# A change to a kernel

A Trainium2 kernel in raw Bass. Each change is traced through the code before it is run; then its result is given, and at the end why.

## The inputs

From the reference program:

~~~python
kernel_name = 'mk_macaron_d1_jaxref_r4_7bb860'
_drawn_inputs = setup_inputs
def setup_inputs(seed: int=0):
    np.random.seed(seed)
    _w = jnp.asarray
    def _L0_attn_setup():
        import jax, jax.numpy as jnp
        import numpy as np
        D_MODEL = 256
        N_HEAD = 16
        SEQ = 512
        BATCH = 2
        key = jax.random.key(seed)
        x = jax.random.normal(key, (BATCH, SEQ, D_MODEL), dtype=jnp.float32)
        return {'x': x}
    _L0_attn_in = _L0_attn_setup()
    def _L0_ffn_setup():
        import jax, jax.numpy as jnp
        import numpy as np
        BLOCK = 16
        _GRID = jnp.array([0.0, 0.5, 1.0, 1.5, 2.0, 3.0, 4.0, 6.0], dtype=jnp.float32)
        _MID = jnp.array([0.25, 0.75, 1.25, 1.75, 2.5, 3.5, 5.0], dtype=jnp.float32)
        def fp4_quant_dequant(x):
            shape = x.shape
            xb = x.reshape(shape[:-1] + (shape[-1] // BLOCK, BLOCK))
            scale = jnp.max(jnp.abs(xb), axis=-1, keepdims=True) / 6.0
            scale = jnp.maximum(scale, jnp.float32(1e-12))
            xn = xb / scale
            idx = jnp.searchsorted(_MID, jnp.abs(xn))
            q = _GRID[idx] * jnp.sign(xn) * scale
            return q.reshape(shape)
        def fp4_linear(x, w):
            xq = fp4_quant_dequant(x)
            wq = fp4_quant_dequant(w)
            return jnp.einsum('bsk,nk->bsn', xq, wq)
        key = jax.random.key(seed)
        k1, k2, k3, k4 = jax.random.split(key, 4)
        H, I = (256, 704)
        x = jax.random.normal(k1, (4, 1024, H), dtype=jnp.float32)
        w_gate = jax.random.normal(k2, (I, H), dtype=jnp.float32) * 0.02
        w_up = jax.random.normal(k3, (I, H), dtype=jnp.float32) * 0.02
        w_down = jax.random.normal(k4, (H, I), dtype=jnp.float32) * 0.02
        return {'x': x, 'w_gate': w_gate, 'w_up': w_up, 'w_down': w_down}
    _L0_ffn_in = _L0_ffn_setup()
    _d = {'L0_attn_x': _L0_attn_in['x'], 'L0_ffn_w_gate': _L0_ffn_in['w_gate'], 'L0_ffn_w_up': _L0_ffn_in['w_up'], 'L0_ffn_w_down': _L0_ffn_in['w_down']}
    _x0 = _d['L0_attn_x']
    _d['L0_attn_x'] = jax.random.normal(jax.random.fold_in(jax.random.key(seed), 1), (16, 512, 256), dtype=_x0.dtype)
    del _x0
    return _d
def setup_inputs(seed=0):
    import zlib
    import numpy as np
    out = dict(_drawn_inputs(seed))
    spreads = {}
    factors = {}
    for name, (base, spread) in spreads.items():
        noise = np.random.default_rng([zlib.crc32(name.encode()), seed]).standard_normal(out[name].shape)
        drawn = base * np.exp(spread * noise) if base else spread * noise
        out[name] = jnp.asarray(drawn.astype(out[name].dtype))
    for name, factor in factors.items():
        out[name] = (out[name] * factor).astype(out[name].dtype)
    return out
~~~

## The kernel

This version passes the check below. Parts that the changes do not touch are left out, as marked.

~~~python
from contextlib import ExitStack
import numpy as np
import concourse.bass as bass
from concourse import mybir
F32 = mybir.dt.float32
F32R = mybir.dt.float32r
BF16 = mybir.dt.bfloat16
ALU = mybir.AluOpType
ACT = mybir.ActivationFunctionType
AX_X = mybir.AxisListType.X
ds = bass.ds
P = 128
BLK = 16
MAGIC = float(2.0 ** 22)
NUDGE = 1.0 + 2.0 ** -21
TINY = 1e-12
EPS = 1e-5
def macaron_kernel(nc, x_dram, wg_dram, wu_dram, wd_dram, out_dram):
    B, S, D = x_dram.shape
    I = wg_dram.shape[0]
    NT = B * S // P
    NPAIR = NT // 2
    KD = D // P
    NI = -(-I // P)
    IR = I - (NI - 1) * P
    HALF = I // 2
    XB, HB = D // BLK, I // BLK
    assert KD == 2 and NI == 6 and IR == 64 and HALF <= 512
    HD = 16
    H = D // HD
    TPS = S // P
    GH = 4
# ... lines 33 to 41 stand in the diff
            return ctx.enter_context(nc.sbuf_tensor(name, shape, dt))
        def sem(name):
            return ctx.enter_context(nc.semaphore(name))
        duo = [ctx.enter_context(nc.psum_tensor(f"duo{i}", [P, 2, 512], F32)) for i in range(3)]
        bank = [duo[2][:, 0, :], duo[2][:, 1, :]]
        bank += [ctx.enter_context(nc.psum_tensor(f"bank{i}", [P, 512], F32))[:, :] for i in (6, 7)]
        x = sb("x", [P, NT, D])
        gu_hi = sb("gu_hi", [P, KD, 2 * I], F32R)
        gu_lo = sb("gu_lo", [P, KD, 2 * I], F32R)
        dn_hi = sb("dn_hi", [P, NI, D], F32R)
        dn_lo = sb("dn_lo", [P, NI, D], F32R)
        xT_hi = sb("xT_hi", [P, 2, KD, P], F32R)
        xT_lo = sb("xT_lo", [P, 2, KD, P], F32R)
        hT_hi = sb("hT_hi", [P, 2, NI, P], F32R)
# ... lines 56 to 62 stand in the diff
        veps = sb("veps", [P, 4])
        rstd = sb("rstd", [P, 4])
        newton = sb("newton", [P, 4])
        ARENA = 20992
        arena = sb("arena", [P, ARENA])
        class Carve:
            def __init__(self, at=0):
                self.at = at
            def __call__(self, shape, dt=F32):
                n = int(np.prod(shape))
                words = n if dt == F32 else (n + 1) // 2
                v = arena[:, self.at:self.at + words]
                self.at += words
                assert self.at <= ARENA, self.at
                if dt != F32:
                    v = v.bitcast(dt)
                names = "abcd"[:len(shape)]
                if len(shape) > 1:
                    v = v.rearrange(f"p ({' '.join(names)}) -> p {' '.join(names)}",
                                    **{k: s for k, s in zip(names[1:], shape[1:])})
                return v
        cv = Carve()
        xh = cv([2, D])
        x_max, x_rs, x_ns = cv([2 * XB]), cv([2 * XB]), cv([2 * XB])
        x_den = cv([2 * XB])
        x_n, x_y, x_q = cv([2 * D]), cv([2 * D]), cv([2 * D])
        x_mag, x_code = cv([2 * D], BF16), cv([2 * D], BF16)
        silu = cv([2, HALF])
        h_at = cv.at
        h = cv([2, 2, I])
        h_max, h_den, h_rs, h_ns = (cv([2, HB]) for _ in range(4))
# ... lines 94 to 99 left out
        WCOLS = [GUW, GUW, DW]
        WOFF = [0, GUW, 2 * GUW]
        w_src = cv([2 * GUW + DW])
        w_max, w_den, w_rs, w_ns = (cv([GUW // BLK]) for _ in range(4))
        w_n = Carve(hq_at)([GUW])
        cv = Carve(h_at)
        w_mag, w_code = cv([GUW], BF16), cv([GUW], BF16)
        cv = Carve()
        vext = cv([2, TPS, H, 32])
        ltok = cv([2, TPS, GH, P], BF16)
        a_res = cv([TPS, GH, HD])
        LT = cv([NG, GH, S], BF16)
        RT = cv([NG, GH, S], BF16)
        prob = [cv([GH, S - kt * P]) for kt in range(TPS)]
        oT = cv([S])
        rsum = cv([TPS, GH])
        ctxo = cv([2, TPS, GH, HD])
        const_ready = sem("const_ready")
        passed = sem("passed")
        w_loaded = sem("w_loaded")
        wsem = {k: sem("w_" + k) for k in ("cleared", "max", "den", "rs", "ns", "n", "mag", "y", "code",
                                            "quant", "turned", "hi", "lo")}
        x_loaded = [sem("x_loaded0"), sem("x_loaded1")]
        stored = [sem("stored0"), sem("stored1")]
        NAMES = ("ln_bn", "ln_stats", "ln_var", "ln_pow", "ln_nt", "ln_rstd", "ln_done",
                 "x_max", "x_den", "x_rs", "x_ns", "x_norm", "x_mag", "x_y", "x_code", "x_quant",
                 "x_turned", "xT_hi", "xT_lo", "gu", "silu", "h_mul",
                 "h_max", "h_den", "h_rs", "h_ns", "h_norm", "h_mag", "h_y", "h_code", "h_quant",
# ... lines 128 to 135 stand in the diff
        def at_least(eng, s, v):
            if not (isinstance(v, int) and v <= 0):
                eng.wait_ge(s, v)
        def apart(eng):
            eng.sem_inc(passed, 1)
        def blocks(v):
            return v.rearrange("p (n b) -> p n b", b=BLK)
        def per_block(v, n):
            return v.rearrange("p (n b) -> p n b", b=1).broadcast_to([P, n, BLK])
        class Step:
            def __init__(self, j, u, first=None):
                self.j, self.u, self.s = j, u, 2 * j + u
                self.least = self.s if first is None else first
            def has(self, lag, n):
                return not isinstance(self.s, int) or 0 <= self.s - lag < n
            def half(self, k):
                return self.j + (self.u + k) // 2
        LAG = 3
        def run_steps(eng, step):
            for s in range(-1, 4):
                step(Step(s // 2, s % 2))
            with eng.Fori(2, NPAIR // 2 - 1) as j:
                for u in range(2):
                    step(Step(j, u))
            for s in range(NPAIR - 2, NPAIR + LAG):
                step(Step(s // 2, s % 2))
        def ffn_sync(sp, f):
            if f == 0:
                xs = x_dram.rearrange("b s d -> (b s) d").rearrange("(t p) d -> p t d", p=P)
                def load(j, u):
                    sp.dma_start(x[:, ds(4 * j + 2 * u, 2), :],
# ... lines 167 to 169 left out
                with sp.Fori(1, NPAIR // 2) as j:
                    for u in range(2):
                        sp.wait_ge(x_loaded[u], 16 * j)
                        apart(sp)
                        load(j, u)
            else:
                os_ = out_dram.rearrange("b s d -> (b s) d").rearrange("(t p) d -> p t d", p=P)
                def store(j, u):
                    sp.dma_start(os_[:, ds(4 * j + 2 * u, 2), :],
                                 x[:, ds(4 * j + 2 * u, 2), :]).then_inc(stored[u], 16)
                for u in range(2):
                    sp.wait_ge(ffn_sem[1]["x_added"], u + 1)
                    store(0, u)
                with sp.Fori(1, NPAIR // 2) as j:
                    for u in range(2):
                        sp.wait_ge(ffn_sem[1]["x_added"], 2 * j + u + 1)
                        apart(sp)
                        sp.wait_ge(stored[u], 16 * j)
                        apart(sp)
                        store(j, u)
                for u in range(2):
                    sp.wait_ge(stored[u], 16 * (NPAIR // 2))
        def ffn_tensor(pe, f):
            q = ffn_sem[f]
            pT, h4, h2, pY = bank[0], bank[1], bank[2], bank[3]
            def turn_h(g, t, par):
                T = 2 * g + t
                pe.wait_ge(q["h_quant"], T + 1)
                at_least(pe, q["hT_lo"], 2 * T - 1)
                for k in range(4):
                    mm = pe.transpose(h4[:, k * P:(k + 1) * P], h_q[:, par, t, k * P:(k + 1) * P], ident[:, :])
                mm.then_inc(q["h_turned"], 1)
                at_least(pe, q["hT_lo"], 2 * T)
                pe.transpose(h2[:, 0:P], h_q[:, par, t, 4 * P:5 * P], ident[:, :])
                pe.transpose(h2[0:IR, P:2 * P], h_q[:, par, t, 5 * P:I], ident[:, :]).then_inc(q["h_turned"], 1)
            def gate_up(d, u):
# ... lines 206 to 208 left out
                at_least(pe, q["h_mul"], 4 * d + u - 1)
# ... lines 210 to 219 left out
            def turn_x(a):
                pe.wait_ge(q["x_quant"], a + 1)
                at_least(pe, q["xT_lo"], a)
# ... lines 223 to 225 left out
            def down(g):
                at_least(pe, q["x_added"], g)
# ... lines 228 to 236 left out
            def step(st):
                s, par = st.s, (st.u + 1) % 2
                g = st.has(3, NPAIR)
                d = st.has(1, NPAIR)
                if g:
                    turn_h(s - 3, 0, par)
# ... lines 243 to 245 left out
                if g:
                    turn_h(s - 3, 1, par)
# ... lines 248 to 250 left out
                if st.has(0, NPAIR):
# ... lines 252 to 254 left out
            run_steps(pe, step)
        def ffn_scalar(act, f):
            q = ffn_sem[f]
            pT, h4, h2 = bank[0], bank[1], bank[2]
            def h_mag_(e, t):
                act.wait_ge(q["h_norm"], 2 * e + t + 1)
                at_least(act, q["h_code"], 2 * e + t - 1)
# ... lines 262 to 277 left out
            def x_mag_(n):
                act.wait_ge(q["x_norm"], n + 1)
                at_least(act, q["x_code"], n)
                act.activation(x_mag, x_n, ACT.Abs, scale=MAGIC).then_inc(q["x_mag"], 1)
            def step(st):
                s = st.s
                e, g, d = st.has(2, NPAIR), st.has(3, NPAIR), st.has(1, NPAIR)
# ... lines 285 to 298 left out
                if st.has(-1, NPAIR):
                    x_mag_(s + 1)
                if st.has(0, NPAIR):
                    x_hi(s)
            run_steps(act, step)
        def rstd_steps(pool, q, n, base):
            pool.wait_ge(q["ln_stats"], base + 1)
            apart(pool)
            v, r, t = veps[:, 0:n], rstd[:, 0:n], newton[:, 0:n]
            pool.tensor_scalar(v, mv[:, 0:n, 1], EPS, None, ALU.add).then_inc(q["ln_var"], 1)
            pool.wait_ge(q["ln_var"], base + 1)
            pool.tensor_tensor(r, v, neg_half[:, 0:n], ALU.pow).then_inc(q["ln_pow"], 1)
            pool.wait_ge(q["ln_pow"], base + 1)
            pool.tensor_tensor(t, r, r, ALU.mult).then_inc(q["ln_nt"], 1)
            pool.wait_ge(q["ln_nt"], 3 * base + 1)
            pool.tensor_tensor(t, t, v, ALU.mult).then_inc(q["ln_nt"], 1)
            pool.wait_ge(q["ln_nt"], 3 * base + 2)
            apart(pool)
            pool.tensor_scalar(t, t, -0.5, 1.5, ALU.mult, ALU.add).then_inc(q["ln_nt"], 1)
            pool.wait_ge(q["ln_nt"], 3 * base + 3)
            pool.tensor_tensor(r, r, t, ALU.mult).then_inc(q["ln_rstd"], 1)
        def ffn_pool(pool, f):
            q = ffn_sem[f]
            def x_quant(a):
                pool.wait_ge(q["x_code"], a + 1)
                at_least(pool, q["x_turned"], a)
                pool.tensor_tensor(blocks(x_q), blocks(x_code), per_block(x_ns, 2 * XB),
                                   ALU.mult).then_inc(q["x_quant"], 1)
            def h_quant(e, t, par):
                pool.wait_ge(q["h_code"], 2 * e + t + 1)
                at_least(pool, q["h_turned"], 4 * (e - 2) + 2 * t + 2)
                pool.tensor_tensor(blocks(h_q[:, par, t, :]), blocks(h_code[:, t, :]),
                                   per_block(h_ns[:, t, :], HB), ALU.mult).then_inc(q["h_quant"], 1)
            def x_norm(n):
                pool.wait_ge(q["x_rs"], n + 1)
                at_least(pool, q["x_quant"], n)
                apart(pool)
                pool.tensor_scalar(x_ns, x_max, -1.0 / 6.0, -TINY, ALU.mult, ALU.min).then_inc(q["x_ns"], 1)
                pool.tensor_tensor(blocks(x_n), xh.rearrange("p t (n b) -> p (t n) b", b=BLK),
                                   per_block(x_rs, 2 * XB), ALU.mult).then_inc(q["x_norm"], 1)
            def h_norm(d, t, par):
                pool.wait_ge(q["h_rs"], 2 * d + t + 1)
                at_least(pool, q["h_quant"], 2 * d + t - 1)
                apart(pool)
                pool.tensor_scalar(h_ns[:, t, :], h_max[:, t, :], -1.0 / 6.0, -TINY, ALU.mult,
                                   ALU.min).then_inc(q["h_ns"], 1)
                pool.tensor_tensor(blocks(h_n[:, t, :]), blocks(h[:, par, t, :]),
                                   per_block(h_rs[:, t, :], HB), ALU.mult).then_inc(q["h_norm"], 1)
            def step(st):
                s = st.s
                e, d, n = st.has(2, NPAIR), st.has(1, NPAIR), st.has(-1, NPAIR)
                if st.has(0, NPAIR):
# ... lines 351 to 364 left out
            run_steps(pool, step)
        def ffn_vector(dve, f):
            q = ffn_sem[f]
            pT, h4, h2, pY = bank[0], bank[1], bank[2], bank[3]
            def ln_stats(n, st):
# ... lines 370 to 375 left out
                apart(dve)
                dve.bn_aggr(mv[:, 0, :], stats[:, 0, :])
                dve.bn_aggr(mv[:, 1, :], stats[:, 1, :]).then_inc(q["ln_stats"], 1)
            def ln_apply(n):
                dve.wait_ge(q["ln_rstd"], n + 1)
                at_least(dve, q["x_norm"], n)
                for t in range(2):
                    op = dve.tensor_scalar(xh[:, t, :], x[:, ds(2 * n + t, 1), :].rearrange("p t d -> p (t d)"),
                                           mv[:, t, 0:1], rstd[:, t:t + 1], ALU.subtract, ALU.mult)
                op.then_inc(q["ln_done"], 1)
            def factors(src, mx, den, rs, key, i):
                dve.tensor_reduce(mx, src, AX_X, ALU.max, apply_absolute_value=True).then_inc(q[key + "_max"], 1)
                dve.wait_ge(q[key + "_max"], i + 1)
                dve.tensor_scalar(den, mx, NUDGE / 6.0, NUDGE * TINY, ALU.mult, ALU.max).then_inc(q[key + "_den"], 1)
                dve.wait_ge(q[key + "_den"], i + 1)
                dve.reciprocal(rs, den).then_inc(q[key + "_rs"], 1)
            def x_factors(n):
                dve.wait_ge(q["ln_done"], n + 1)
                factors(xh.rearrange("p t (n b) -> p (t n) b", b=BLK), x_max, x_den, x_rs, "x", n)
            def h_factors(d, t, par):
                dve.wait_ge(q["h_mul"], 4 * d + 2 * t + 2)
                at_least(dve, q["h_norm"], 2 * d + t - 1)
                factors(blocks(h[:, par, t, :]), h_max[:, t, :], h_den[:, t, :], h_rs[:, t, :], "h", 2 * d + t)
            def grid(mag, xn, y, code, key, i, done):
# ... lines 400 to 403 left out
                at_least(dve, q[key + "_quant"], done)
                dve.scalar_tensor_tensor(out=code, in0=mag, scalar=1.5 * MAGIC, in1=y, op0=ALU.max,
                                         op1=ALU.subtract).then_inc(q[key + "_code"], 1)
            def h_lo(g, t):
                T = 2 * g + t
                dve.wait_ge(q["hT_hi"], 2 * T + 1)
                dve.tensor_tensor(hT_lo[:, t, 0:4, :], h4[:, :].rearrange("p (k n) -> p k n", k=4),
                                  hT_hi[:, t, 0:4, :].bitcast(F32), ALU.subtract).then_inc(q["hT_lo"], 1)
                dve.wait_ge(q["hT_hi"], 2 * T + 2)
                dve.tensor_tensor(hT_lo[:, t, 4, :], h2[:, 0:P], hT_hi[:, t, 4, :].bitcast(F32), ALU.subtract)
                dve.tensor_tensor(hT_hi[IR:P, t, 5, :], h2[0:IR, P:2 * P], hT_hi[0:IR, t, 5, :].bitcast(F32),
                                  ALU.subtract).then_inc(q["hT_lo"], 1)
            def h_mul(d, u, par):
                t, c = divmod(u, 2)
                at_least(dve, q["h_norm"], 2 * (d - 2) + t + 1)
                dve.wait_ge(q["silu"], 4 * d + u + 1)
                dve.tensor_tensor(h[:, par, t, c * HALF:(c + 1) * HALF], silu[:, u % 2, :],
                                  duo[u % 2][:, 1, 0:HALF], ALU.mult).then_inc(q["h_mul"], 1)
            def x_lo(a):
                dve.wait_ge(q["xT_hi"], a + 1)
                dve.tensor_tensor(xT_lo[:, :, :, :], pT[:, :].rearrange("p (t k n) -> p t k n", t=2, k=KD),
                                  xT_hi[:, :, :, :].bitcast(F32), ALU.subtract).then_inc(q["xT_lo"], 1)
            def add_y(g):
                dve.wait_ge(q["y"], g + 1)
                xp = x[:, ds(2 * g, 2), :]
                dve.scalar_tensor_tensor(out=xp, in0=pY[:, :].rearrange("p (t d) -> p t d", t=2), scalar=0.5,
                                         in1=xp, op0=ALU.mult, op1=ALU.add).then_inc(q["x_added"], 1)
            def step(st):
                s = st.s
                par = (st.u + 1) % 2
                e, d, g = st.has(2, NPAIR), st.has(1, NPAIR), st.has(3, NPAIR)
                if st.has(-1, NPAIR):
                    ln_stats(s + 1, st)
                if st.has(0, NPAIR):
                    grid(x_mag, x_n, x_y, x_code, "x", s, s)
                if st.has(4, NPAIR):
# ... lines 440 to 444 left out
                if d:
                    h_mul(s - 1, 0, par)
                if e:
                    grid(h_mag[:, 1, :], h_n[:, 1, :], h_y[:, 1, :], h_code[:, 1, :], "h", 2 * s - 3, 2 * s - 4)
                if d:
                    h_mul(s - 1, 1, par)
                    h_factors(s - 1, 0, par)
                if g:
                    h_lo(s - 3, 1)
                if st.has(-1, NPAIR):
                    ln_apply(s + 1)
                    x_factors(s + 1)
                if d:
                    h_mul(s - 1, 2, par)
                    h_mul(s - 1, 3, par)
                    h_factors(s - 1, 1, par)
                if st.has(0, NPAIR):
                    x_lo(s)
            run_steps(dve, step)
            add_y(NPAIR - 1)
        class Grp:
            def __init__(self, j, c):
                self.j, self.c, self.G = j, c, 8 * j + c
            def has(self, k):
                return not isinstance(self.G, int) or 0 <= self.G + k < NGRP
            def seq(self, k):
                m = (self.c + k) // 4
                return 2 * self.j + m, m % 2
        def run_groups(eng, step):
            for c in (-3, -2, -1):
                step(Grp(0, c))
            for c in range(8):
                step(Grp(0, c))
            with eng.Fori(1, NGRP // 8 - 1) as j:
                for c in range(8):
                    step(Grp(j, c))
            for c in range(8):
                step(Grp(NGRP // 8 - 1, c))
            step(Grp(NGRP // 8, 0))
        def attn_sync(sp):
            def step(st):
                k = st.G + 2
                if st.has(2):
                    g, slot = (st.c + 2) % 4, (st.c + 2) % 2
                    sp.wait_ge(at["l_copied"], 2 * k + 2)
# ... lines 490 to 500 stand in the diff
        def attn_tensor(pe):
            pO, pT = bank[2], bank[3]
            def turn_l(st, v):
                k = st.G + 2
                g, slot = (st.c + 2) % 4, (st.c + 2) % 2
# ... lines 506 to 512 stand in the diff
                        mm = pe.transpose(o[:, hh, t * P:(t + 1) * P], ltok[:, slot, t, 2 * v + hh, :], ident_bf[:, :])
                mm.then_inc(at["l_turned"], 1)
            def score(st, kt, hp):
# ... lines 516 to 522 stand in the diff
                for hh in range(2):
                    hd = 2 * hp + hh
                    mm = pe.matmul(duo[pos % 3][:, hh, 0:w], LT[:, g, hd, kt * P:(kt + 1) * P],
                                   RT[:, g, hd, kt * P:S], start=True, stop=True)
                mm.then_inc(at["scores"], 1)
            def pv(st, kt, k):
                G = st.G + k
# ... lines 530 to 537 stand in the diff
                    mm = pe.matmul(pO[32 * j:32 * j + 32, kt * P:S], vext[:, par, kt, GH * g + j, :],
                                   prob[kt][:, j, :], start=(kt == 0), stop=(kt == TPS - 1))
# ... lines 540 to 546 stand in the diff
                mm.then_inc(at["o_turned"], 1)
            def step(st):
                cur, prev, nxt = st.has(0), st.has(-1), st.has(2)
# ... lines 550 to 575 stand in the diff
                if not st.has(0):
                    return
                for kt in range(TPS):
                    un = 4 * st.G + kt
                    at_least(act, at["pv"], un - 3)
                    for hp in range(2):
                        w = S - kt * P
                        act.wait_ge(at["scores"], 2 * un + hp + 1)
                        act.activation(prob[kt][:, 2 * hp:2 * hp + 2, :], duo[(2 * kt + hp) % 3][:, :, 0:w], ACT.Exp,
# ... lines 585 to 616 stand in the diff
                pool.wait_ge(at["ctx"], st.G)
                xs = x[:, ds(TPS * bseq, TPS), GH * HD * g:GH * HD * (g + 1)]
                pool.tensor_tensor(xs, xs, ctxo[:, slot, :, :, :].rearrange("p t h d -> p t (h d)"),
                                   ALU.add).then_inc(at["x_added"], 1)
            def step(st):
                cur = st.has(0)
                if st.c % 4 == 0 and st.has(4):
                    rstd_steps(pool, at, 4, st.seq(4)[0])
                if not isinstance(st.G, int) or st.G > -3:
                    pass
                elif st.G == -3:
# ... lines 628 to 644 stand in the diff
            pO, pT = bank[2], bank[3]
            def ln(bseq, par, pvd):
                for t in range(TPS):
                    bn = dve.bn_stats(stats[:, t, :],
                                      x[:, ds(TPS * bseq + t, 1), :].rearrange("p t d -> p (t d)"))
                bn.then_inc(at["ln_bn"], 1)
                dve.wait_ge(at["ln_bn"], bseq + 1)
                apart(dve)
                for t in range(TPS):
                    ag = dve.bn_aggr(mv[:, t, :], stats[:, t, :])
                ag.then_inc(at["ln_stats"], 1)
            def ln_apply(bseq, par, pvd):
                dve.wait_ge(at["ln_rstd"], bseq + 1)
                at_least(dve, at["pv"], pvd)
                for t in range(TPS):
                    op = dve.tensor_scalar(vext[:, par, t, :, 0:HD],
# ... lines 661 to 680 stand in the diff
                dve.wait_ge(at["l_turned"], 2 * k + v + 1)
# ... lines 682 to 693 stand in the diff
                dve.tensor_copy(oT, pO[:, :]).then_inc(at["o_copied"], 1)
            def context(st):
                slot = (st.c - 1) % 2
                dve.wait_ge(at["o_turned"], st.G)
                at_least(dve, at["x_added"], st.G - 2)
                o = pT[:, :].rearrange("p (t h d) -> p t h d", t=TPS, h=GH)
                dve.reciprocal(rsum, o[:, :, :, HD]).then_inc(at["rsum"], 1)
                dve.wait_ge(at["rsum"], st.G)
                dve.tensor_tensor(ctxo[:, slot, :, :, :], o[:, :, :, 0:HD],
                                  rsum.unsqueeze(3).broadcast_to([P, TPS, GH, HD]), ALU.mult).then_inc(at["ctx"], 1)
            def step(st):
                cur, prev, nxt = st.has(0), st.has(-1), st.has(2)
                ln_now = (st.c % 4 == 0 and st.has(4)) or (isinstance(st.G, int) and st.G == -3)
                if ln_now:
                    if isinstance(st.G, int) and st.G == -3:
                        bq, par, pvd = 0, 0, 0
                    else:
# ... lines 711 to 738 stand in the diff
        w_gu = [wrows(w_src[:, WOFF[i]:WOFF[i] + GUW], NI) for i in range(2)]
        w_dn = wrows(w_src[:, WOFF[2]:WOFF[2] + DW], KD)
        TURNS = []
        for i in range(2):
            for k in range(KD):
                TURNS.append((i, k, 0, 4))
                TURNS.append((i, k, 4, 6))
        NTURN_GU = len(TURNS)
        for k in range(NI):
            TURNS.append((2, k, 0, KD))
        def w_sync(sp):
            for i, w in enumerate((wg_dram, wu_dram)):
                sp.dma_start(w_gu[i][:, 0:NI - 1, :],
                             w[0:(NI - 1) * P, :].rearrange("(t p) k -> p t k", p=P)).then_inc(w_loaded, 16)
                sp.dma_start(w_gu[i][0:IR, NI - 1, :], w[(NI - 1) * P:I, :]).then_inc(w_loaded, 16)
            sp.dma_start(w_dn, wd_dram.rearrange("(t p) k -> p t k", p=P)).then_inc(w_loaded, 16)
        def w_parts(i):
            n = WCOLS[i]
            return (w_src[:, WOFF[i]:WOFF[i] + n], w_n[:, 0:n], w_mag[:, 0:n], w_code[:, 0:n], n // BLK)
        def w_vector(dve):
            q = wsem
            for i in range(2):
                dve.memset(w_gu[i][IR:P, NI - 1, :], 0.0).then_inc(q["cleared"], 1)
            dve.memset(dn_lo[IR:P, NI - 1, :].bitcast(F32), 0.0).then_inc(q["cleared"], 1)
            dve.wait_ge(q["cleared"], 3)
            dve.wait_ge(w_loaded, 16 * 5)
            for i in range(3):
                src, n_, mag, code, nb = w_parts(i)
                at_least(dve, q["ns"], i)
                dve.tensor_reduce(w_max[:, 0:nb], blocks(src), AX_X, ALU.max,
                                  apply_absolute_value=True).then_inc(q["max"], 1)
                dve.wait_ge(q["max"], i + 1)
                dve.tensor_scalar(w_den[:, 0:nb], w_max[:, 0:nb], NUDGE / 6.0, NUDGE * TINY, ALU.mult,
# ... lines 772 to 775 left out
                dve.scalar_tensor_tensor(out=src, in0=mag, scalar=1.5 * MAGIC, in1=n_, op0=ALU.max,
                                         op1=ALU.add).then_inc(q["y"], 1)
                dve.wait_ge(q["y"], i + 1)
                at_least(dve, q["quant"], i)
                dve.scalar_tensor_tensor(out=code, in0=mag, scalar=1.5 * MAGIC, in1=src, op0=ALU.max,
                                         op1=ALU.subtract).then_inc(q["code"], 1)
            for m, (i, k, t0, t1) in enumerate(TURNS):
                dve.wait_ge(q["hi"], m + 1)
                b = w_bank(m)
                if i < 2:
                    n = min((t1 - t0) * P, I - t0 * P)
                    c = i * I + t0 * P
                    dve.tensor_tensor(gu_lo[:, k, c:c + n], b[:, 0:n], gu_hi[:, k, c:c + n].bitcast(F32),
                                      ALU.subtract).then_inc(q["lo"], 1)
                else:
                    r = P if k < NI - 1 else IR
                    dve.tensor_tensor(dn_lo[0:r, k, :], b[0:r, 0:D], dn_hi[0:r, k, :].bitcast(F32),
                                      ALU.subtract).then_inc(q["lo"], 1)
        def w_bank(m):
            return (bank + [duo[0][:, 0, :], duo[0][:, 1, :]])[m % 4]
        def w_pool(pool):
            q = wsem
            for i in range(3):
                src, n_, mag, code, nb = w_parts(i)
                pool.wait_ge(q["rs"], i + 1)
                at_least(pool, q["code"], i)
                pool.tensor_tensor(blocks(n_), blocks(src), per_block(w_rs[:, 0:nb], nb), ALU.mult)\
                    .then_inc(q["n"], 1)
                at_least(pool, q["quant"], i)
                pool.tensor_scalar(w_ns[:, 0:nb], w_max[:, 0:nb], -1.0 / 6.0, -TINY, ALU.mult,
                                   ALU.min).then_inc(q["ns"], 1)
                pool.wait_ge(q["ns"], i + 1)
                pool.wait_ge(q["code"], i + 1)
                pool.tensor_tensor(blocks(src), blocks(code), per_block(w_ns[:, 0:nb], nb), ALU.mult)\
                    .then_inc(q["quant"], 1)
        def w_scalar(act):
            q = wsem
            for i in range(3):
                _, n_, mag, _, _ = w_parts(i)
                act.wait_ge(q["n"], i + 1)
                at_least(act, q["code"], i)
                act.activation(mag, n_, ACT.Abs, scale=MAGIC).then_inc(q["mag"], 1)
            for m, (i, k, t0, t1) in enumerate(TURNS):
                act.wait_ge(q["turned"], m + 1)
                b = w_bank(m)
                if i < 2:
                    n = min((t1 - t0) * P, I - t0 * P)
                    c = i * I + t0 * P
                    act.activation(gu_hi[:, k, c:c + n], b[:, 0:n], ACT.Copy).then_inc(q["hi"], 1)
                elif k < NI - 1:
                    act.activation(dn_hi[:, k, :], b[:, 0:D], ACT.Copy).then_inc(q["hi"], 1)
                else:
                    act.activation(dn_hi[IR:P, k, :], b[0:IR, 0:D], ACT.Copy)
# ... lines 829 to 835 stand in the diff
                b = w_bank(m)
                for t in range(t0, t1):
                    if i < 2:
                        r = P if t < NI - 1 else IR
                        mm = pe.transpose(b[:, (t - t0) * P:(t - t0) * P + r],
                                          w_gu[i][0:r, t, k * P:(k + 1) * P], ident[0:r, 0:r])
                    else:
                        r = P if k < NI - 1 else IR
                        mm = pe.transpose(b[0:r, t * P:(t + 1) * P], w_dn[:, t, k * P:k * P + r], ident[:, :])
                mm.then_inc(q["turned"], 1)
        block = ctx.enter_context(nc.Block())
        @block.sync
        def _(sp):
            w_sync(sp)
            ffn_sync(sp, 0)
            attn_sync(sp)
            ffn_sync(sp, 1)
        @block.gpsimd
# ... lines 854 to 867 stand in the diff
            pool.memset(vext[:, :, :, :, HD + 1:32].rearrange("p a t h d -> p (a t h) d"), 0.0)
            pool.memset(vext[:, :, :, :, HD].rearrange("p a t h -> p (a t h)"), 1.0).then_inc(at["ones"], 1)
            attn_pool(pool)
            ffn_pool(pool, 1)
        @block.scalar
        def _(act):
            w_scalar(act)
            ffn_scalar(act, 0)
            act.wait_ge(ffn_sem[0]["x_added"], NPAIR)
            attn_scalar(act)
            act.wait_ge(at["x_added"], NGRP)
            ffn_scalar(act, 1)
        @block.tensor
        def _(pe):
            w_tensor(pe)
            ffn_tensor(pe, 0)
            pe.wait_ge(ffn_sem[0]["x_added"], NPAIR)
            pe.wait_ge(at["ones"], 1)
            attn_tensor(pe)
            pe.wait_ge(at["x_added"], NGRP)
            ffn_tensor(pe, 1)
        @block.vector
        def _(dve):
            w_vector(dve)
            ffn_vector(dve, 0)
            dve.wait_ge(ffn_sem[0]["x_added"], NPAIR)
            attn_vector(dve)
            dve.wait_ge(at["x_added"], NGRP)
# ... lines 896 to 912 left out
~~~

## The check

Each version is built for the chip and then run in the instruction-level simulator with its race detector on. The run must end, and the outputs must be finite and agree with the reference within bounds. A version can fail by a data race, a semaphore race, a deadlock, NaN or inf, wrong values, a read of memory that it has not written, or a refusal by the build. The simulator fills memory that was never written with NaN and refuses most reads of bytes that still belong to an earlier tile.

## Change 1, to the kernel above

~~~diff
--- before.py
+++ after.py
@@ -33,9 +33,7 @@
     NG = H // GH
     NGRP = B * NG
     assert TPS == 4 and NG == 4
-    LPART = [0, 0, 0, 1, 1, 1, 2, 2]
-    RPART = [0, 1, 2, 0, 1, 2, 0, 1]
-    LROW = {0: 0, 1: 3, 2: 6}
+    A_AT, B_AT, C_AT = (0, 1, 6), (2, 3, 5), (4, 7)
     ctx = ExitStack()
     with ctx:
         def sb(name, shape, dt=F32):
@@ -56,7 +54,6 @@
         hT_lo = sb("hT_lo", [P, 2, NI - 1, P], F32R)
         ident = sb("ident", [P, P])
         ident_bf = sb("ident_bf", [P, P], BF16)
-        causal = sb("causal", [P, P])
         neg_half = sb("neg_half", [P, 4])
         stats = sb("stats", [P, 4, 6])
         mv = sb("mv", [P, 4, 2])
@@ -128,8 +125,8 @@
                  "h_turned", "hT_hi", "hT_lo", "y", "x_added")
         ffn_sem = [{k: sem(f"f{f}_{k}") for k in NAMES} for f in range(2)]
         ANAMES = ("ln_bn", "ln_stats", "ln_var", "ln_pow", "ln_nt", "ln_rstd", "ln_done",
-                  "ones", "part_a", "res_a", "part_b", "part_c", "l_turned", "l_copied",
-                  "scores", "probs", "mask_p", "mask_v", "pv", "o_copied", "o_turned", "rsum", "ctx", "x_added")
+                  "ones", "part_a", "res_a", "part_b", "part_c", "copies", "l_turned", "l_copied",
+                  "scores", "probs", "mask", "pv", "o_copied", "o_turned", "rsum", "ctx", "x_added")
         at = {k: sem("a_" + k) for k in ANAMES}
         r_loaded = [sem("r_loaded0"), sem("r_loaded1")]
         self_p = sem("self_p")
@@ -490,11 +487,10 @@
                     apart(sp)
                     at_least(sp, at["scores"], 8 * (k - 3))
                     apart(sp)
-                    at_least(sp, r_loaded[slot], 128 * st_half(st))
+                    at_least(sp, r_loaded[slot], 32 * st_half(st))
                     apart(sp)
-                    for r, part in enumerate(RPART):
-                        sp.dma_start(RT[HD * r:HD * r + HD, g, :, :],
-                                     LT[HD * LROW[part]:HD * LROW[part] + HD, g, :, :]).then_inc(r_loaded[slot], 16)
+                    sp.dma_start(RT[0:P - HD, g, :, :], LT[HD:P, g, :, :]).then_inc(r_loaded[slot], 16)
+                    sp.dma_start(RT[P - HD:P, g, :, :], LT[0:HD, g, :, :]).then_inc(r_loaded[slot], 16)
             def st_half(st):
                 return 4 * st.j + (st.c + 2) // 2
             run_groups(sp, step)
@@ -506,7 +502,7 @@
                 if v == 0:
                     pe.wait_ge(at["part_c"], k + 1)
                 at_least(pe, at["l_copied"], 2 * k + v)
-                at_least(pe, at["ctx"], st.G - 1 if v == 0 else st.G)
+                at_least(pe, at["ctx"], st.G - 1)
                 o = pT[:, :].bitcast(BF16).rearrange("p (h n) -> p h n", h=2)
                 for hh in range(2):
                     for t in range(TPS):
@@ -516,7 +512,7 @@
                 n = 8 * st.G + 2 * kt + hp
                 g = st.c % 4
                 if kt == 0 and hp == 0:
-                    pe.wait_ge(r_loaded[st.c % 2], 128 * (4 * st.j + st.c // 2 + 1))
+                    pe.wait_ge(r_loaded[st.c % 2], 32 * (4 * st.j + st.c // 2 + 1))
                 pos = 2 * kt + hp
                 at_least(pe, at["probs"], n - {0: 1, 1: 1, 2: 4}.get(pos, 2))
                 w = S - kt * P
@@ -530,8 +526,7 @@
                 _, par = st.seq(k)
                 g = (st.c + k) % 4
                 un = 4 * G + kt
-                pe.wait_ge(at["mask_v"], un + 1)
-                pe.wait_ge(at["mask_p"], un + 1)
+                pe.wait_ge(at["mask"], 2 * un + 2)
                 if kt == 0:
                     at_least(pe, at["o_copied"], G)
                 for j in range(GH):
@@ -540,7 +535,7 @@
                 mm.then_inc(at["pv"], 1)
             def turn_o(st):
                 pe.wait_ge(at["o_copied"], st.G)
-                at_least(pe, at["l_copied"], 2 * st.G + 5 if st.has(2) else 2 * NGRP)
+                at_least(pe, at["l_copied"], 2 * st.G + 6 if st.has(2) else 2 * NGRP)
                 at_least(pe, at["ctx"], st.G - 1)
                 for t in range(TPS):
                     mm = pe.transpose(pT[:, t * P:(t + 1) * P], oT[:, t * P:(t + 1) * P], ident[:, :])
@@ -550,26 +545,28 @@
                 if cur:
                     score(st, 0, 0)
                     score(st, 0, 1)
-                if prev:
-                    pv(st, 3, -1)
                 if nxt:
                     turn_l(st, 0)
+                if prev:
+                    pv(st, 2, -1)
                 if cur:
                     score(st, 1, 0)
                     score(st, 1, 1)
+                if prev:
+                    pv(st, 3, -1)
+                if cur:
+                    score(st, 2, 0)
+                    score(st, 2, 1)
+                if nxt:
+                    turn_l(st, 1)
+                if cur:
                     pv(st, 0, 0)
+                    score(st, 3, 0)
+                    score(st, 3, 1)
                 if prev:
                     turn_o(st)
                 if cur:
-                    score(st, 2, 0)
-                    score(st, 2, 1)
                     pv(st, 1, 0)
-                if nxt:
-                    turn_l(st, 1)
-                if cur:
-                    score(st, 3, 0)
-                    score(st, 3, 1)
-                    pv(st, 2, 0)
             run_groups(pe, step)
         def attn_scalar(act):
             def step(st):
@@ -585,32 +582,14 @@
                                        scale=float(HD) ** -0.5).then_inc(at["probs"], 1)
             run_groups(act, step)
         def attn_pool(pool):
-            def part_a(st):
-                k = st.G + 3
-                _, par = st.seq(3)
-                g, slot = (st.c + 3) % 4, (st.c + 3) % 2
-                bseq = st.seq(3)[0]
-                pool.wait_ge(at["ln_done"], bseq + 1)
-                at_least(pool, at["l_turned"], 2 * (k - 1))
-                apart(pool)
-                src = vext[:, par, :, GH * g:GH * g + GH, 0:HD]
-                for r in range(3):
-                    op = pool.tensor_copy(ltok[:, slot, :, :, HD * r:HD * r + HD], src)
-                op.then_inc(at["part_a"], 1)
-            def part_b(st):
-                slot = (st.c + 3) % 2
-                pool.wait_ge(at["res_a"], st.G + 4)
-                apart(pool)
-                for r in range(3, 6):
-                    op = pool.tensor_copy(ltok[:, slot, :, :, HD * r:HD * r + HD], a_res)
-                op.then_inc(at["part_b"], 1)
             def mask(st, kt):
                 un = 4 * st.G + kt
-                pool.wait_ge(at["probs"], 2 * un + 1)
-                apart(pool)
-                pd = prob[kt][:, 0:2, 0:P]
-                pool.affine_select(out=pd, in_=pd, compare_op=ALU.is_ge, fill=0.0, base=0,
-                                   pattern=[[0, 2], [1, P]], channel_multiplier=-1).then_inc(at["mask_p"], 1)
+                for hp in range(2):
+                    pool.wait_ge(at["probs"], 2 * un + hp + 1)
+                    apart(pool)
+                    pd = prob[kt][:, 2 * hp:2 * hp + 2, 0:P]
+                    pool.affine_select(out=pd, in_=pd, compare_op=ALU.is_ge, fill=0.0, base=0,
+                                       pattern=[[0, 2], [1, P]], channel_multiplier=-1).then_inc(at["mask"], 1)
             def add(st):
                 bseq = st.seq(-1)[0]
                 g, slot = (st.c - 1) % 4, (st.c - 1) % 2
@@ -628,17 +607,11 @@
                     rstd_steps(pool, at, 4, 0)
                 if cur:
                     mask(st, 0)
-                if st.has(3):
-                    part_a(st)
-                if cur:
                     mask(st, 1)
-                if st.has(3):
-                    part_b(st)
-                if cur:
-                    mask(st, 2)
                 if st.has(-1):
                     add(st)
                 if cur:
+                    mask(st, 2)
                     mask(st, 3)
             run_groups(pool, step)
         def attn_vector(dve):
@@ -661,20 +634,38 @@
                                            x[:, ds(TPS * bseq + t, 1), :].rearrange("p t (h d) -> p (t h) d", d=HD),
                                            mv[:, t, 0:1], rstd[:, t:t + 1], ALU.subtract, ALU.mult)
                 op.then_inc(at["ln_done"], 1)
-            def res_a(st):
+            def th(v):
+                return v.rearrange("p t h d -> p (t h) d")
+            def copies(stack, at0, step):
+                src, first = stack[:, :, HD * at0:HD * at0 + HD], at0 + 1
+                for_ = stack.rearrange("p n (r d) -> p n r d", d=HD)[:, :, first:first + step + 1:step, :]
+                return for_, src.unsqueeze(2).broadcast_to([P, TPS * GH, 2, HD])
+            def parts(st, stage):
                 par = st.seq(3)[1]
+                k = st.G + 3
                 g, slot = (st.c + 3) % 4, (st.c + 3) % 2
-                dve.wait_ge(at["part_a"], st.G + 4)
-                at_least(dve, at["part_b"], st.G + 3)
-                dve.tensor_tensor(a_res, vext[:, par, :, GH * g:GH * g + GH, 0:HD], ltok[:, slot, :, :, 0:HD],
-                                  ALU.subtract).then_inc(at["res_a"], 1)
-            def part_c(st):
-                slot = (st.c + 3) % 2
-                dve.wait_ge(at["part_b"], st.G + 4)
-                for r in (6, 7):
-                    op = dve.tensor_tensor(ltok[:, slot, :, :, HD * r:HD * r + HD], a_res,
-                                           ltok[:, slot, :, :, 3 * HD:4 * HD], ALU.subtract)
-                op.then_inc(at["part_c"], 1)
+                stack = th(ltok[:, slot, :, :, :])
+                xg = vext[:, par, :, GH * g:GH * g + GH, 0:HD]
+                if stage == 0:
+                    dve.wait_ge(at["ln_done"], st.seq(3)[0] + 1)
+                    at_least(dve, at["l_turned"], 2 * (k - 1))
+                    dve.tensor_copy(ltok[:, slot, :, :, 0:HD], xg).then_inc(at["part_a"], 1)
+                elif stage == 1:
+                    dve.wait_ge(at["part_a"], k + 1)
+                    dve.tensor_tensor(a_res, xg, ltok[:, slot, :, :, 0:HD], ALU.subtract).then_inc(at["res_a"], 1)
+                    dve.tensor_copy(*copies(stack, A_AT[0], A_AT[2] - A_AT[1])).then_inc(at["copies"], 1)
+                elif stage == 2:
+                    dve.wait_ge(at["res_a"], k + 1)
+                    dve.tensor_copy(stack[:, :, HD * B_AT[0]:HD * B_AT[0] + HD], th(a_res)).then_inc(at["part_b"], 1)
+                else:
+                    dve.wait_ge(at["part_b"], k + 1)
+                    two = [P, TPS * GH, 2, HD]
+                    dve.tensor_copy(*copies(stack, B_AT[0], B_AT[2] - B_AT[1])).then_inc(at["copies"], 1)
+                    dve.tensor_tensor(
+                        stack.rearrange("p n (r d) -> p n r d", d=HD)[:, :, C_AT[0]:C_AT[1] + 1:C_AT[1] - C_AT[0], :],
+                        th(a_res).unsqueeze(2).broadcast_to(two),
+                        stack[:, :, HD * B_AT[0]:HD * B_AT[0] + HD].unsqueeze(2).broadcast_to(two),
+                        ALU.subtract).then_inc(at["part_c"], 1)
             def l_copy(st, v):
                 g = (st.c + 2) % 4
                 k = st.G + 2
@@ -682,12 +673,6 @@
                 at_least(dve, at["scores"], 8 * (k - 3))
                 dve.tensor_copy(LT[:, g, 2 * v:2 * v + 2, :],
                                 pT[:, :].bitcast(BF16).rearrange("p (h n) -> p h n", h=2)).then_inc(at["l_copied"], 1)
-            def mask(st, kt):
-                un = 4 * st.G + kt
-                dve.wait_ge(at["probs"], 2 * un + 2)
-                pd = prob[kt][:, 2:4, 0:P]
-                dve.tensor_tensor(pd, pd, causal[:, :].rearrange("p (a n) -> p a n", a=1).broadcast_to([P, 2, P]),
-                                  ALU.mult).then_inc(at["mask_v"], 1)
             def o_copy(st):
                 dve.wait_ge(at["pv"], 4 * st.G)
                 at_least(dve, at["o_turned"], st.G - 1)
@@ -711,28 +696,27 @@
                         bq, par = st.seq(4)
                         pvd = 4 * st.G
                     ln(bq, par, pvd)
-                if cur:
-                    mask(st, 0)
-                if prev:
-                    o_copy(st)
-                if ln_now:
+                cut = st.has(3)
+                if ln_now and not prev:
                     ln_apply(bq, par, pvd)
                 if nxt:
                     l_copy(st, 0)
-                if cur:
-                    mask(st, 1)
-                if st.has(3):
-                    res_a(st)
+                if cut:
+                    parts(st, 0)
+                if prev:
+                    o_copy(st)
+                if ln_now and prev:
+                    ln_apply(bq, par, pvd)
+                if cut:
+                    parts(st, 1)
+                if nxt:
+                    l_copy(st, 1)
+                if cut:
+                    parts(st, 2)
                 if prev:
                     context(st)
-                if cur:
-                    mask(st, 2)
-                if nxt:
-                    l_copy(st, 1)
-                if st.has(3):
-                    part_c(st)
-                if cur:
-                    mask(st, 3)
+                if cut:
+                    parts(st, 3)
             run_groups(dve, step)
         def wrows(v, n):
             return v.rearrange("p (t k) -> p t k", t=n)
@@ -829,7 +813,7 @@
                     act.activation(dn_hi[0:IR, k, :], b[0:IR, 0:D], ACT.Copy).then_inc(q["hi"], 1)
         def w_tensor(pe):
             q = wsem
-            pe.wait_ge(const_ready, 7)
+            pe.wait_ge(const_ready, 5)
             for m, (i, k, t0, t1) in enumerate(TURNS):
                 pe.wait_ge(q["quant"], i + 1)
                 at_least(pe, q["lo"], m - 3)
@@ -854,14 +838,11 @@
         def _(pool):
             pool.memset(ident[:, :], 0.0).then_inc(const_ready, 1)
             pool.memset(ident_bf[:, :], 0.0).then_inc(const_ready, 1)
-            pool.memset(causal[:, :], 1.0).then_inc(const_ready, 1)
             pool.memset(neg_half[:, :], -0.5).then_inc(const_ready, 1)
-            pool.wait_ge(const_ready, 4)
+            pool.wait_ge(const_ready, 3)
             for m in (ident, ident_bf):
                 pool.affine_select(out=m[:, :], in_=m[:, :], compare_op=ALU.not_equal, fill=1.0, base=0,
                                    pattern=[[-1, P]], channel_multiplier=1).then_inc(const_ready, 1)
-            pool.affine_select(out=causal[:, :], in_=causal[:, :], compare_op=ALU.is_ge, fill=0.0, base=0,
-                               pattern=[[1, P]], channel_multiplier=-1).then_inc(const_ready, 1)
             w_pool(pool)
             ffn_pool(pool, 0)
             pool.wait_ge(ffn_sem[0]["x_added"], NPAIR)
~~~

### Trace

**Step 1. Hunks in order.**
- Constants: `LPART/RPART/LROW` go; `A_AT, B_AT, C_AT = (0, 1, 6), (2, 3, 5), (4, 7)` arrive. `causal` (512 bytes per partition) goes.
- Semaphores: `copies` and `mask` replace `mask_p` and `mask_v`.
- `attn_sync`: eight DMAs into `RT` become two; `r_loaded` goes from 128 to 32 per group.
- `turn_l`, `score`, `pv`, `turn_o`: changed waits on `ctx`, `r_loaded`, `mask`, `l_copied`. The tensor step is reordered; `pv` 2 moves to the next step.
- Pool: `part_a`/`part_b` go; `mask` takes both head pairs.
- Vector: `parts` in four stages replaces `res_a`/`part_c` and Pool's copies; `mask` goes; the step is reordered.
- `const_ready`: 7 to 5, with Pool's own wait 4 to 3.

**Step 2. Does the new row layout give the same products?** By 16-row block, `ltok` holds A A B B C B A C. `RT[0:P - HD]` takes `LT[HD:P]` and `RT[P - HD:P]` takes `LT[0:HD]`, a rotation by one: A B B C B A C A. Products are AA, AB, BB, BC, CB, BA, AC, CA. The old lists give AA AB AC BA BB BC CA CB. Same set, CC missing in both.

**Step 3. Do the slices hit those blocks?** A: `at0=0`, step 6-1=5, `1:7:5` gives 1 and 6. B: `at0=2`, step 2, `3:6:2` gives 3 and 5. C: `4:8:3` gives 4 and 7. With 0 and 2 written directly, all eight blocks are written before a transpose reads 128 columns. Output is [P,16,2,16] with steps 128, 80 or 32 or 48, 1; sources have a zero step. That is dim 0 plus three free dims, partitions start at 0, and all is SBUF, so the two-input quadrant hazard is absent. The subtract's dtypes match the old `part_c`; the two-block copies are BF16 to BF16. The stepped slice syntax is not printed elsewhere; nothing shown refuses it.

**Step 4. Same-engine read-after-write in `parts`.** The Trainium skill's VectorE page warns that program order alone does not protect this. Stage 0 waits `ln_done` before reading `vext`. Stage 1 waits `part_a >= k+1` before reading block 0, for both the subtract and the copies. Stage 2 waits `res_a >= k+1` before `a_res`. Stage 3 waits `part_b >= k+1` before block 2; `a_res` was covered in stage 2. At G=-3, k=0 and every wait is 1, met by the preceding increment. Closed.

**Step 5. Nobody waits on `copies`; can PE read blocks 1, 6, 3, 5 early?** PE waits `part_c >= k+1`, and `part_c` is on the last Vector instruction of the set. ScalarE, VectorE and GpSimd queues are strict FIFO by the skill's PSUM page, and the unchanged `bn_aggr` and `ln_apply` groups also signal only on the last of several writes. The `copies` value is thus superfluous for order.

**Step 6. Reuse of `ltok` and `a_res`.** Group k rewrites the slot of k-2; `l_turned >= 2 * (k - 1)` is met when k-2's second transpose ends. For k=2 (G=-1) this is 2, from group 0's turns in step -2. `a_res` is rewritten in step G; before that `l_copy(st, 0)` waits for a transpose that itself waited for step G-1's `part_c`. Ordered.

**Step 7. DMAs.** `st_half` counts earlier loads of a slot: j=0, c=2 gives 2 loads (k=0, 2), value 64. PE for c=2 waits 32*(0+1+1)=64, both loads of groups 0 and 2. The next load on a slot is issued only after the earlier full count, so partial increments cannot mix. `LT[g]` and `RT[g]` reuse is guarded by `scores >= 8*(k-3)`, and those scores waited on `r_loaded`. Both DMAs read after `l_copied >= 2k+2`.

**Step 8. `pT` sharing.** In step G the order is turn_l 0, turn_l 1, turn_o. Turn_l needs `ctx >= G-1`, the context of group G-2, the last turn_o. Turn_l 1 also needs `l_copied >= 2k+1`. Turn_o needs 2G+6 = 2(G+2)+2, both copies. At G=62 `has(2)` is false and the value is 128, the total. Context G-1 waits `o_turned >= G`. No overlap between PE writes and Vector reads of the bank remains.

**Step 9. `pv`, masks and `prob`.** Pool increments `mask` twice per unit; `2 * un + 2` needs both, and Pool reached them after `probs >= 2un+2`. ScalarE rewrites `prob[kt]` after `pv >= un-3`, the same kt of the previous group. In `pO` the order is 0, 1 in step G, then 2, 3 in step G+1, then kt 0 of the next group after `o_copied`; so `start` clears nothing open. The select keeps query column >= key partition, as `causal` did.

**Step 10. Can the new orders deadlock? Middle trip G.**
- PE: scores 0 need `probs >= 8G-1` and 8G, from step G-1.
- turn_l 0 needs step G-1's `part_c` and `ctx`. pv(2,-1) needs mask 8G-2 and pv(3,-1) needs 8G; Pool gives both after its G-1 `add`, which needs ctx G-1, made in Vector's step G-1.
- Score 1 needs at most 8G+1. Score 2 needs 8G+3. Turn_l 1 needs only l_copy 0. pv(0,0) needs mask 0 and o_copy, whose `pv >= 4G` is already met.
- Score 3 needs 8G+5, i.e. ScalarE kt=2, which needs pv(2,-1): done earlier in the step.
- Turn_o needs l_copy 1, which follows o_copy, ln_apply and parts 1. Pool's `add` sits before mask 2, and nothing up to turn_o needs mask 2.
No cycle.

**Step 11. Ends and `ln_apply`.** At G=-3 and G=0 `prev` is false, so it runs first with pvd 0; stage 0 at G=-3 then finds `ln_done` 1. At G=8 it follows o_copy, `pv >= 32`, and rewrites the half of `vext` used by groups 4 to 7, whose pv are all complete. Group 12's parts come in step 9, after it. At G=64 only pv 2, 3, turn_o, o_copy, context and add run; waits are 128, 64, 64, all reachable.

**Step 12. Constants.** Three memsets, a wait for 3, two selects: total 5, PE waits 5. No printed line reads `causal` any more. Left-out lines cannot be checked for other `const_ready` waits.

**Step 13. Weighing.** No fault was found. The riskiest new access is PE's transpose reading blocks written by the unwaited `copies` instructions; `pe.wait_ge(at["part_c"], k + 1)` on the in-order Vector queue closes it. Residual risk lies in the strided slice and in how strictly the detector treats same-engine work. The version is expected to pass.

Verdict before the run: it passes the check (chance of passing: 87 in 100).

### Result

The version passed the check.

## Why change 1 passed

A near version deadlocked:

~~~text
DeadlockException: Deadlock detected!
simulate(): machine quiescent with 57 timeline(s) still parked — deadlock:
  core 0 I-2665: parked on SemWait { wait: SyncWait { sync_type: semaphore, id: 207, ant_name: Some("a_scores"), wait_mode: sem_ge_imm, wait_value: Some(1), wait_reg: None }, receive_overhead_ns: 8 }
  core 0 I-4829: parked on SemWait { wait: SyncWait { sync_type: semaphore, id: 203, ant_name: Some("a_part_c"), wait_mode: sem_ge_imm, wait_value: Some(1), wait_reg: None }, receive_overhead_ns: 29 }
[cut]
~~~

From that version to this one:

~~~diff
--- before.py
+++ after.py
@@ -698,4 +698,6 @@
                     ln(bq, par, pvd)
                 cut = st.has(3)
+                if ln_now and not prev:
+                    ln_apply(bq, par, pvd)
                 if nxt:
                     l_copy(st, 0)
@@ -704,5 +706,5 @@
                 if prev:
                     o_copy(st)
-                if ln_now:
+                if ln_now and prev:
                     ln_apply(bq, par, pvd)
                 if cut:
~~~

The easiest place to break was the first Vector step, `G == -3`. There `cut` is true (k=0), while `nxt` and `prev` are false. Stage 0 of `parts` begins with `dve.wait_ge(at["ln_done"], st.seq(3)[0] + 1)`, a wait for 1. The only increment of `ln_done` in the attention part is at the end of `ln_apply`, on the same Vector queue. A producer placed behind its own waiter on one in-order queue can never run.

The line that keeps it right is `if ln_now and not prev:` followed by `ln_apply(bq, par, pvd)`, ahead of `parts(st, 0)`. The near version had only `if ln_now:` after stage 0 and `o_copy`. Its message fits: I-4829 is parked on `a_part_c` >= 1, which only stage 3 of `parts` raises, and I-2665 on `a_scores` >= 1, which PE cannot raise until it passes `part_c`. The parked Vector instruction is likely in the cut part.

Later, at G=4 and beyond, `ln_apply` may follow stage 0, since stage 0 then needs only a sequence normalised four groups before; and its own wait `at_least(dve, at["pv"], pvd)`, with `pvd = 4 * st.G`, the value `o_copy` waits for, covers the half of `vext` being rewritten. The rule, that a wait whose only producer sits on its own queue needs that producer earlier in the queue, comes from the code and the skill's statement that the Vector queue is strict FIFO.

On a chip. No chip run of this version is shown, and a pass in the simulator leaves that open.

The trace in hindsight. Step 11 decided it: `ln_apply` comes first at G=-3, so stage 0 "finds `ln_done` 1". The final step ranks the `copies` instructions as riskiest, though the near run shows the tight spot was `ln_apply`'s place.

Step 10 is false in "Turn_l 1 needs only l_copy 0": `turn_l` also waits `at_least(pe, at["ctx"], st.G - 1)` for both values of `v`; turn_l 0 has met it by then.

Step 11 is false in "waits are 128, 64, 64" at G=64: `pv` also waits for `mask` 510 and 512, and `o_copy` for `pv` 256, all reachable.

The pass settles the residual doubts over the strided slice and the detector, in the simulator only. Step 12 left other `const_ready` waits to left-out lines.

To carry over. When a change moves a consumer onto the engine that also produces its input, run the first, partly empty pipeline step by hand and check that the producer is issued before the wait on that same queue.
